# A change to a kernel

A Trainium2 kernel in Tile. Each change is traced through the code before it is run; then its result is given, and at the end why.

## The inputs

From the reference program:

~~~python
kernel_name = 'mk_gnn_resnorm_d1_gnn_r16_0762b3'
~~~

The reference program's inputs, by name, type and shape:

~~~text
x: float32 [512, 768]
src: int32 [16896]
dst: int32 [16896]
L0_gnn_W1: float32 [768, 6144]
L0_gnn_a_src1: float32 [8, 768]
L0_gnn_a_dst1: float32 [8, 768]
L0_gnn_b1: float32 [6144]
L0_gnn_W2: float32 [6144, 768]
L0_gnn_a_src2: float32 [1, 768]
L0_gnn_a_dst2: float32 [1, 768]
L0_gnn_b2: float32 [768]
~~~

## The kernel

This version passes the check below. Parts that the changes do not touch are left out, as marked.

~~~python
from contextlib import ExitStack
import concourse.bass as bass
import concourse.tile as tile
from concourse import mybir
from concourse._compat import with_exitstack
from concourse.masks import make_identity
F32 = mybir.dt.float32
F16 = mybir.dt.float16
BF16 = mybir.dt.bfloat16
I32 = mybir.dt.int32
U16 = mybir.dt.uint16
AF = mybir.ActivationFunctionType
# ... lines 13 to 44 left out
):
    nc = tc.nc
    P = 128
    N, D = x.shape
    H = a_src1.shape[0]
    E = src.shape[0]
    NT = N // P
    DC = D // P
    HALF = D // 2
    EC = E // P
    EH = EC // 2
    HK = DC // 2
    HN = N // 2
    SQ = 32
    L, R = slice(0, HALF), slice(HALF, D)
    assert N == NT * P and NT == 4 and D == DC * P and E == EC * P and EC == 2 * EH and EH <= P
    assert N <= 512 and HALF <= 512 and DC == 2 * HK
    const = ctx.enter_context(tc.tile_pool(name="const", bufs=1))
    keep = ctx.enter_context(tc.tile_pool(name="keep", bufs=1))
    wpool = ctx.enter_context(tc.tile_pool(name="weights", bufs=1))
    hpool = ctx.enter_context(tc.tile_pool(name="hpool", bufs=2))
    small = ctx.enter_context(tc.tile_pool(name="small", bufs=4))
    qpool = ctx.enter_context(tc.tile_pool(name="qpool", bufs=4))
    drows = ctx.enter_context(tc.tile_pool(name="drows", bufs=2, space=bass.MemoryType.DRAM))
# ... lines 69 to 72 left out
    bc = ctx.enter_context(tc.tile_pool(name="bc", bufs=1, space=bass.MemoryType.PSUM))
    mm = counting.enter_context(tc.tile_pool(name="mm0", bufs=3, space=bass.MemoryType.PSUM))
    held = counting.enter_context(tc.tile_pool(name="held", bufs=2, space=bass.MemoryType.PSUM))
    def row_bcast(ap_row):
        return bass.AP(tensor=ap_row.tensor, offset=ap_row.offset, ap=[[0, P], [1, D]])
    idx_i = ohp.tile([EH, 2, 2, P], I32, name="idx_i")
    for j, v in enumerate((dst, src)):
        nc.sync.dma_start(idx_i[:, j], v.rearrange("(r c p) -> c r p", p=P, c=EH))
    def load_x():
        t_ = hpool.tile([P, NT, D], F32, name="hs")
        for t in range(NT):
            nc.sync.dma_start(t_[:, t, :], x[t * P:(t + 1) * P, :])
        return t_
    W1, W2, A = {}, {}, {}
    def load_w(W, h, slot, m):
        t1 = wpool.tile([P, HK, HALF], F32, name=f"{slot}t1")
        upper = m[:HK * P, :].rearrange("(k p) d -> p k d", p=P)
        nc.sync.dma_start(t1, upper[:, :, L])
        nc.gpsimd.dma_start(t1, upper[:, :, R], accum_op=ALU.add)
        rows_ = wpool.tile([P, DC, D], F32, name=f"{slot}r")
        W[h] = [rows_[:, :HK], rows_[:, HK:], t1]
        for k in range(DC):
            nc.sync.dma_start(W[h][k // HK][:, k % HK, :], m[k * P:(k + 1) * P, :])
        def rest():
            nc.gpsimd.dma_start(W[h][0][:, :, R], m[HK * P:, R].rearrange("(k p) d -> p k d", p=P),
                                accum_op=ALU.add)
        return rest
    TH = 2 * P
    def third(rows_, k, n):
        return rows_[:, 2 * k:2 * k + 2, n * TH:(n + 1) * TH]
    def square(t_, j):
        return t_[:, j * 2 * TH:(j + 1) * 2 * TH].rearrange("p (k n) -> p k n", k=2)
    CHUNKS = {"w1": ((0, 3), (2, 5), (1, 4)), "w2": ((0, 1), (2, 3), (4, 5))}
    def add_up(o, i):
        nc.gpsimd.dma_start(o, i, accum_op=ALU.add)
    def thirds_of(m, slot, flat, rows_):
        chunks = CHUNKS[slot]
        def part(k, n):
            lo, hi = chunks[k]
            return m[lo * P:(hi + 1) * P, n * TH:(n + 1) * TH].rearrange("(k p) d -> p k d", p=P)[:, ::hi - lo]
        def load_rows(k):
            for j, c in enumerate(chunks[k]):
                nc.sync.dma_start(rows_[:, 2 * k + j, :], m[c * P:(c + 1) * P, :])
        def load_pairs():
            pair_ = flat(1)
            for j, (p, k0, k1, n) in enumerate((("P13", 0, 2, 2), ("P12", 0, 1, 0))):
                B_[p] = square(pair_, j)
                nc.sync.dma_start(B_[p], part(k0, n))
                add_up(B_[p], part(k1, n))
        def load_four(*names):
            four = flat(4)
            for j, p in enumerate(("P11", "P10")):
                B_[p] = square(four, j)
                if p in names:
                    nc.sync.dma_start(B_[p], part(0, 1))
            add_up(B_["P11"], part(1, 1))
        raw = {(k, n): third(rows_, k, n) for k in range(3) for n in range(3)}
        B_ = dict(P8=raw[0, 2], P9=raw[0, 0], P5=raw[0, 1], P14=raw[2, 1], P4=raw[2, 0], P0=raw[1, 2], P3=raw[2, 2],
                  P7=raw[1, 0], P1=raw[1, 1])
# ... lines 132 to 137 left out
        ops = dict(P2=op("P2", "P12", "P13", ALU.subtract), P6=op("P6", "P14", "P4", ALU.subtract),
                   P4=op("P4", "P13", "P4", ALU.add), P10=op("P10", "P5", "P1", ALU.add), P0=op("P0", "P12", "P0", ALU.add),
                   P1=op("P1", "P6", "P1", ALU.add), P3=op("P3", "P10", "P3", ALU.subtract), P7=op("P7", "P6", "P7", ALU.add))
        return B_, part, load_rows, load_pairs, load_four, ops
    def load_thirds(h):
        tiles = {}
# ... lines 144 to 147 left out
        rows_ = wpool.tile([P, DC, D], F32, name="w2r")
        B_, part, load_rows, load_pairs, load_four, ops = thirds_of(w1[:, h * D:(h + 1) * D], "w2", flat, rows_)
# ... lines 150 to 156 left out
    def load_second(h):
        B_, part, load_rows, load_pairs, load_four, ops = thirds_of(w2[h * D:(h + 1) * D, :], "w1", w1_sums.get, w1_rows)
        def load_rest():
            load_rows(1)
            add_up(B_["P1"], part(1, 2))
            load_rows(2)
            add_up(B_["P14"], part(0, 1))
            add_up(B_["P0"], B_["P12"])
            load_four("P11", "P10")
            add_up(B_["P10"], B_["P1"])
        ops["P7"] = lambda: add_up(B_["P7"], B_["P6"])
        return B_, ops, load_pairs, lambda: load_rows(0), load_rest
    def load_w1(h, slot="w2"):
        return load_w(W1, h, slot, w1[:, h * D:(h + 1) * D])
    def load_w2(h, slot):
        return load_w(W2, h, slot, w2[h * D:(h + 1) * D, :])
    def load_a(h, a_s, a_d):
        A[h] = []
        for name, a in (("a_s", a_s), ("a_d", a_d)):
            v = wpool.tile([P, D], F32, name=name)
            nc.sync.dma_start(v, row_bcast(a))
            A[h].append(v)
    x_sb = hpool.tile([P, NT, D], F32, name="hs")
    w1_rows = wpool.tile([P, DC, D], F32, name="w1r")
    w1_halves = {j: wpool.tile([P, HK, HALF], F32, name=f"w1t{j}") for j in (1, 2, 4)}
# ... lines 182 to 201 left out
    def sums_by_dma(W_, m, slot):
        lo_, hi_, t1_ = W_
        t2, t4 = (w1_halves[j] if slot == "w1" else wpool.tile([P, HK, HALF], F32, name=f"{slot}t{j}") for j in (2, 4))
# ... lines 205 to 208 left out
        return dict(P1=lo_[:, :, L], P2=hi_[:, :, L], P3=hi_[:, :, R], P4=t4, P5=t1_, P6=t2,
                    P7=lo_[:, :, R]), additions
# ... lines 211 to 216 left out
        for _ in range(n):
# ... lines 218 to 297 left out
    absent = keep.tile([P, NT, N], BF16, name="absent")
# ... lines 299 to 304 left out
    def left(aT, s):
        a11, a12 = aT[:, :HK, :HN], aT[:, HK:, :HN]
        a21, a22 = aT[:, :HK, HN:], aT[:, HK:, HN:]
        tt = nc.vector.tensor_tensor
        return dict(P1=a11, P2=a12, P3=s[:, 2], P4=a22, P5=s[:, 0], P6=s[:, 1], P7=a21), [
            lambda: tt(s[:, 0], a21, a22, op=ALU.subtract),
            lambda: tt(s[:, 1], s[:, 0], a11, op=ALU.subtract),
            lambda: tt(a21, a11, a21, op=ALU.subtract),
            lambda: tt(s[:, 2], a12, s[:, 1], op=ALU.add),
        ]
    def right(W_, slot):
        lo, hi, t1 = W_
        b11, t3, b21, b22 = lo[:, :, L], lo[:, :, R], hi[:, :, L], hi[:, :, R]
        t2, t4 = (w1_halves[j] if slot == "w1" else wpool.tile([P, HK, HALF], F32, name=f"{slot}t{j}") for j in (2, 4))
        tt = nc.vector.tensor_tensor
        return dict(P1=b11, P2=b21, P3=b22, P4=t4, P5=t1, P6=t2, P7=t3), [
            lambda: tt(t2, t1, b22, op=ALU.add),
            lambda: tt(t4, t2, b21, op=ALU.add),
        ]
    def product(ps, A_, B_, p, i, start, between=None):
        for k in range(HK):
            if between and k == HK - 1:
                between()
            nc.tensor.matmul(ps[:, :HALF], A_[p][:, k, i * P:(i + 1) * P], B_[p][:, k, :],
                             start=start and k == 0, stop=k == HK - 1, skip_group_check=True)
    HS, AL, BC = {}, {}, {}
    def new_alpha(h):
        AL[h] = (wide[:, h % 2, :NT], small.tile([P, NT], F32, name="al_d"))
    def half_logits(h, t):
        return [lambda al=al, a=a, sign=sign: nc.vector.scalar_tensor_tensor(
            scr, HS[h][:, t, :], sign, a, op0=ALU.mult, op1=ALU.mult, accum_out=al[:, t:t + 1])
            for al, a, sign in zip(AL[h], A[h], (1.0, -1.0))]
    def logits(h, feats, t):
        for al, a, sign in zip(AL[h], A[h], (1.0, -1.0)):
# ... lines 339 to 346 stand in the diff
            def multiply():
                if start:
                    bank[i] = mm.tile([P, 512], F32, name="mm")
                product(bank[i], XA, B_, p, i, start)
            return multiply, lambda: empty(i, bank[i][:, :HALF])
        steps = [
            ("P1", True, lambda i, ps: nc.scalar.copy(hs[:, 2 + i, L], ps)),
            ("P2", False, lambda i, ps: nc.scalar.copy(hs[:, i, L], ps)),
            ("P6", True, lambda i, ps: tt(hs[:, i, R], hs[:, 2 + i, L], ps, op=ALU.add)),
            ("P7", True, lambda i, ps: tt(hs[:, 2 + i, R], hs[:, i, R], ps, op=ALU.add)),
            ("P4", False, lambda i, ps: tt(hs[:, 2 + i, L], hs[:, i, R], ps, op=ALU.add)),
            ("P5", True, lambda i, ps: tt(hs[:, 2 + i, R], ps, hs[:, 2 + i, R], op=ALU.subtract)),
            ("P3", False, lambda i, ps: tt(hs[:, i, R], ps, hs[:, i, R], op=ALU.subtract)),
        ]
        return [pair(p, i, start, empty) for p, start, empty in steps for i in range(2)]
    STEPS = dict(P8=("a", (1, 2), 1.0), P13=("x", (1, 2), -1.0), P9=("b", (1, 0), 1.0), P2=("y", (0, 0), 1.0),
                 P4=("x", (1, 0), 1.0), P12=("y", (1, 0), -1.0), P6=("x", (1, 1), 1.0), P0=("y", (1, 2), 1.0),
# ... lines 364 to 370 stand in the diff
            chain, o, sign = STEPS[p]
            copied = fresh and o not in begun
            begun.add(o)
            def multiply(between=None):
                first = chain not in bank
                if first:
                    bank[chain] = mm.tile([P, 512], F32, name="mm")
                for i in range(2):
                    for k in range(2):
                        if between and i == k == 1:
                            between()
                        nc.tensor.matmul(bank[chain][:, i * TH:(i + 1) * TH], A_[p][:, k, i * P:(i + 1) * P], B_[p][:, k, :],
                                         start=first and i == k == 0, stop=k == 1, skip_group_check=True)
            def empty():
                ps = bank[chain].rearrange("p (i n) -> p i n", i=2)
# ... lines 386 to 393 stand in the diff
                    nc.vector.tensor_tensor(out(o), out(o), ps, op=ALU.add if sign > 0 else ALU.subtract)
            return multiply, empty
        return [step(p) for p in order]
    def project_by_thirds(h, A_, B_):
        HS[h] = hpool.tile([P, NT, D], F32, name="hs")
        new_alpha(h)
# ... lines 400 to 407 stand in the diff
            def multiply(between=None):
                if start:
                    bank[i] = mm.tile([P, 512], F32, name="mm")
                product(bank[i], A_, B_, p, i, start, between)
            def empty():
                a, ps = acc(i), bank[i][:, :HALF]
                if new:
                    nc.vector.tensor_scalar(a, ps, 1.0, None, op0=ALU.mult)
                else:
                    nc.vector.tensor_tensor(a, a, ps, op=ALU.subtract if p == "P7" else ALU.add)
            return multiply, empty
        steps = [
            ("P1", True, lambda i: u2[:, i, :], True),
            ("P2", False, lambda i: h2[:, i, L], False),
            ("P6", True, lambda i: u2[:, i, :], False),
            ("P7", True, lambda i: h2[:, 2 + i, R], False),
            ("P4", False, lambda i: h2[:, 2 + i, L], False),
            ("P5", True, lambda i: h2[:, 2 + i, R], False),
            ("P3", False, lambda i: h2[:, i, R], False),
        ]
        return [pair(p, i, *rest) for p, *rest in steps for i in range(2)]
    def weight_sums():
# ... lines 430 to 434 left out
        B_, additions1 = sums_by_dma(W1[1], w1[:, D:2 * D], "w2")
# ... lines 436 to 438 left out
    b1T = const.tile([P, H * DC], F32, name="b1T")
    nb1T = const.tile([P, H * DC], F32, name="nb1T")
    def counted(t, ps):
        nc.scalar.copy(cnt[:, t, :], ps[:, :N])
        nc.scalar.activation(absent[:, t, :], ps[:, :N], AF.Relu, bias=far, scale=NO_EDGE)
# ... lines 444 to 449 left out
    def first_projection(h, XA, B_, between):
        HS[h] = hs = hpool.tile([P, NT, D], F32, name="hs")
        new_alpha(h)
        bank = {}
        def step(p, over, i, out, op):
            def multiply():
                if over is None:
                    bank[p, i] = (held if p == "P1" else mm).tile([P, 512], F32, name="held" if p == "P1" else "mm")
                else:
                    bank[p, i] = bank[over, i]
                product(bank[p, i], XA, B_, p, i, over is None)
            def empty():
                ps, o = bank[p, i][:, :HALF], out(i)
                if op is None:
                    nc.scalar.copy(o, ps)
                else:
                    nc.vector.tensor_tensor(o, o, ps, op=op)
# ... lines 467 to 476 left out
        def firsts():
            for k in range(HK):
                if k == HK - 1:
                    between()
                for i in range(2):
                    if k == 0:
                        bank["P1", i] = held.tile([P, 512], F32, name="held")
                    nc.tensor.matmul(bank["P1", i][:, :HALF], XA["P1"][:, k, i * P:(i + 1) * P], B_["P1"][:, k, :],
                                     start=k == 0, stop=k == HK - 1, skip_group_check=True)
        items = [step(p, over, i, out, op) for p, over, out, op in steps for i in range(2)]
        for i, multiply in enumerate((firsts, lambda: None)):
# ... lines 488 to 494 left out
    def row_out(h):
        turned = small.tile([P, SQ], F32, name="turned", bufs=1)
        nc.vector.transpose(turned, wide[:, h % 2, :])
        row = drows.tile([NT, P], F32, name="drow")
        for j in range(P // SQ):
            nc.sync.dma_start(row[:, j * SQ:(j + 1) * SQ], turned[j * SQ:j * SQ + NT, :])
        BC[h] = qpool.tile([P, N], F32, name="q")
        r = row[:, :]
        nc.sync.dma_start(BC[h], bass.AP(tensor=r.tensor, offset=r.offset, ap=[[0, P], [1, N]]))
    def lift(h, t):
        q = BC[h] if 0 < h < H and t + 1 == NT else qpool.tile([P, N], F32, name="q")
        nc.scalar.activation(q, BC[h][:, :N], AF.Identity, bias=AL[h][1][:, t:t + 1], scale=-1.0)
        return q
    def leak(q):
        nc.vector.scalar_tensor_tensor(q, q, NEG_SLOPE, q, op0=ALU.mult, op1=ALU.min)
    def rank(q, t):
        nmax = small.tile([P, 1], F32, name="nmax")
        nc.vector.tensor_tensor_reduce(out=q, in0=q, in1=(cnt if folded else absent)[:, t, :], scale=1.0,
                                       scalar=-NO_EDGE / 2 if folded else -NO_EDGE, op0=ALU.add, op1=ALU.min, accum_out=nmax)
        if folded:
            dens[t] = small.tile([P, 1], F32, name="den")
            nc.scalar.activation(q, q, AF.Exp, bias=nmax, scale=-1.0, accum_out=dens[t])
        else:
            nc.scalar.activation(q, q, AF.Exp, bias=nmax, scale=-1.0)
        return q
# ... lines 520 to 523 left out
    def fold_count(t):
        nc.vector.tensor_tensor(cnt[:, t, :], absent[:, t, :], cnt[:, t, :], op=ALU.subtract)
# ... lines 526 to 530 left out
    XA, xsums = left(xT, xS)
# ... lines 532 to 537 left out
    if not general:
# ... lines 539 to 569 left out
        def sources(chunks, between):
# ... lines 571 to 611 left out
        pos, made, quarter, waiting = 0, set(), EC // NT, []
        for n, batch in enumerate(batches):
# ... lines 614 to 616 left out
            sources(kinds(batch, False), waiting)
# ... lines 618 to 623 left out
            while n < len(wants) and pos < wants[n]:
                if pos == wholes:
                    pairs = projection(1, XA, B1)
                    items += [(m, e, False) for m, e in pairs[:4]]
                multiply, empty, on_vector = items[pos]
                multiply()
                if on_vector:
                    waiting.append(empty)
# ... lines 632 to 659 left out
    else:
# ... lines 661 to 676 left out
        for m, e, _ in items:
# ... lines 678 to 681 left out
        pairs = projection(1, XA, B1)
# ... lines 683 to 692 left out
    mm = ctx.enter_context(tc.tile_pool(name="mm", bufs=5, space=bass.MemoryType.PSUM))
    late = ctx.enter_context(tc.tile_pool(name="late", bufs=1))
    h2 = late.tile([P, NT, D], F32, name="h2")
    pass_ = late.tile([P, 2, 2 * TH], F32, name="pass")
    veiled = absent.rearrange("p t n -> p (t n)").bitcast(F32).rearrange("p (j n) -> p j n", j=2)
    passed = [t_[:, j] for t_ in (pass_, veiled) for j in range(2)]
    u2 = pass_.rearrange("p j n -> p (j n)")[:, :2 * HALF].rearrange("p (i n) -> p i n", i=2)
    gT = late.tile([P, DC, N], F32, name="gT")
    gS = late.tile([P, 3, HK, HN], F32, name="gS")
# ... lines 702 to 704 left out
    def weigh(q, t, scale=True):
        if folded:
            den = dens.pop(t)
        else:
            den = small.tile([P, 1], F32, name="den")
            nc.vector.scalar_tensor_tensor(q, q, 1.0, cnt[:, t, :], op0=ALU.mult, op1=ALU.mult,
                                           accum_out=den)
        rden = small.tile([P, 1], F32, name="rden")
        nc.vector.tensor_scalar(rden, den, EPS_DEN, None, op0=ALU.add)
        nc.vector.reciprocal(rden, rden)
        if scale:
            nc.vector.tensor_scalar(q, q, rden, None, op0=ALU.mult)
        return rden
    def turn(q, t):
        ps = tr.tile([P, 512], F32, name="tr")
        for s in range(NT):
            nc.tensor.transpose(ps[:, s * P:(s + 1) * P], q[:, s * P:(s + 1) * P], ident)
        nc.scalar.copy(PT[:, :, t * P:(t + 1) * P], ps[:, :N].rearrange("p (s d) -> p s d", d=P))
    parted = {}
    def turn_out(q, t, rden=None):
        if rden is not None:
            nc.scalar.activation(q, q, AF.Copy, scale=rden)
        apart = pS[:, t].rearrange("p k n -> p (k n)") if t < 3 else work.tile([P, N], F32, name="nr")
        apart = apart.bitcast(U16)
        nc.scalar.copy(apart.rearrange("p (h n) -> p h n", h=2), q.bitcast(U16).rearrange("p (n h) -> p h n", h=2))
        parted[t] = work.tile([P, N], F32, name="zr", bufs=3).bitcast(U16)
        nc.sync.dma_start(parted[t].rearrange("p (j d) -> p j d", d=P), apart, transpose=True)
    def turn_in(t):
        nc.scalar.copy(PT.rearrange("p s n -> p (s n)").bitcast(U16).rearrange("p (s n h) -> p s n h", s=NT, h=2)[
            :, :, t * P:(t + 1) * P, :], parted.pop(t).rearrange("p (h s d) -> p s d h", h=2, s=NT))
    def elu(h, c, z, cols, name, spare=None):
        j = h * DC + c
# ... lines 737 to 739 left out
        nc.scalar.activation(neg, z, AF.Relu, bias=nb1T[:, j:j + 1], scale=-1.0)
        nc.scalar.activation(pos, z, AF.Relu, bias=b1T[:, j:j + 1])
        nc.scalar.activation(neg, neg, AF.Exp, scale=-1.0)
        return lambda: nc.vector.scalar_tensor_tensor(gT[:, c, cols], neg, -1.0, pos, op0=ALU.add, op1=ALU.add)
    def aggregate(h, c):
        ps = mm.tile([P, 512], F32, name="mm")
        for s in range(NT):
            nc.tensor.matmul(ps[:, :N], HS[h][:, s, c * P:(c + 1) * P], PT[:, s, :],
# ... lines 748 to 750 left out
    def left_sums(h):
        hs = HS[h]
        a11, a12, a21, a22 = hs[:, :2, L], hs[:, 2:, L], hs[:, :2, R], hs[:, 2:, R]
        s1, s2, s4 = (gS.rearrange("p a k n -> p a (k n)")[:, j, :].rearrange("p (k n) -> p k n", k=2)
                      for j in range(3))
        tt = nc.vector.tensor_tensor
        return dict(P1=a11, P2=a12, P3=s4, P4=a22, P5=s1, P6=s2, P7=a21), [
            lambda: tt(s1, a21, a22, op=ALU.subtract),
            lambda: tt(s2, s1, a11, op=ALU.subtract),
            lambda: tt(a21, a11, a21, op=ALU.subtract),
            lambda: tt(s4, a12, s2, op=ALU.add),
        ]
    def right_sums():
        b11, b12, b21, b22 = PT[:, :2, near], PT[:, :2, far_], PT[:, 2:, near], PT[:, 2:, far_]
        t1, t2, t4 = pS[:, 0], pS[:, 1], pS[:, 2]
        tt = nc.vector.tensor_tensor
        return dict(P1=b11, P2=b21, P3=b22, P4=t4, P5=t1, P6=t2, P7=b12), [
            lambda: tt(t1, b11, b12, op=ALU.add),
            lambda: tt(t2, t1, b22, op=ALU.add),
# ... lines 770 to 782 stand in the diff
            zr = work.tile([P, N], F32, name="zr", bufs=3)
            bank = {}
            def part(p, over=None):
                if over is None:
                    bank[p] = mm.tile([P, 512], F32, name="mm")
                else:
                    bank[p] = bank[over]
                for k in range(2):
                    nc.tensor.matmul(bank[p][:, :HN], A_[p][:, k, c * P:(c + 1) * P], B_[p][:, k, :],
                                     start=over is None and k == 0, stop=k == 1, skip_group_check=True)
                return bank[p][:, :HN]
            nc.scalar.copy(u, part("P1"))
            if h == c == 0:
                logarithm(slice(1, NT))
            if behind:
                behind = behind[0]()
            tt(u, u, part("P6"), op=ALU.add)
            tt(w, u, part("P7"), op=ALU.add)
# ... lines 801 to 816 stand in the diff
        return behind[0]()
    load_a(1, a_src1[1], a_dst1[1])
    gF, xF = gT.rearrange("p c n -> p (c n)"), xS.rearrange("p a k n -> p (a k n)")
    RELOAD = 5
    stored = xdram.tile([P, RELOAD * 2 * TH], F32, name="xd")
    def x_thirds():
        a = {(i, k): xT[:, 2 * k:2 * k + 2, i * TH:(i + 1) * TH] for i in range(2) for k in range(3)}
        X = dict(P2=a[0, 0], P4=a[1, 2], P0=a[1, 1], P8=a[0, 2], P13=a[0, 1], P9=a[1, 0])
        X.update({p: square(gF, j) for j, p in enumerate(("P7", "P1", "P3", "P14", "P11"))})
        X.update({p: square(xF[:, lo:], 0) for lo, p in ((0, "P10"), (D, "P6"), (D + 2 * TH, "P12"), (D + 4 * TH, "P5"))})
        def op(o, u, v, how):
# ... lines 828 to 831 left out
        early = [op(X["P7"], a[0, 0], a[0, 1], minus), op(X["P1"], X["P7"], a[0, 2], minus),
                 op(X["P6"], a[1, 2], X["P1"], minus), op(X["P3"], a[0, 2], a[0, 0], minus), negative(X["P14"], a[0, 2], a[1, 2]),
                 op(xT[:, :HK, HN:], xT[:, :HK, :HN], xT[:, :HK, HN:], minus), op(X["P11"], a[0, 1], a[1, 1], plus)]
        store = lambda: nc.sync.dma_start(stored, gF[:, :RELOAD * 2 * TH])
        late_ = dict(P10=op(X["P10"], X["P1"], a[1, 1], minus), P8=op(X["P8"], a[1, 0], a[1, 2], minus), P13=negative(X["P13"], a[0, 0], a[1, 2]),
                     P9=op(X["P9"], a[1, 0], a[1, 1], minus), P12=negative(X["P12"], a[0, 0], a[1, 1]),
                     P5=op(X["P5"], X["P10"], X["P8"], plus))
        return X, early, store, late_
    def reload_x():
        nc.sync.dma_start(gF[:, :RELOAD * 2 * TH], stored)
    AA, lsums = left_sums(0)
    BB, rsums = right_sums()
    some_logits = half_logits(1, 2)
    def give(t):
        weigh(q[t], t)
        turn_out(q[t], t)
    done = {n: (lambda n=n: pairs[n][1]()) for n in range(4, 13)}
    beside = {4: [lambda: give(0)], 5: [done[4]], 6: [done[5]], 7: [done[6], lambda: give(1)],
              8: [done[7], lambda: leak(q[3]), lambda: rank(q[3], 3), lambda: turn_in(0)], 9: [lambda: give(2), done[8]],
              10: [lambda: give(3), lambda: turn_in(1), done[9]], 11: [done[10], lsums[0]],
              12: [done[11], lambda: turn_in(2), *lsums[1:3]], 13: [done[12], lambda: turn_in(3), lambda: logarithm(slice(0, 1)), *rsums[:2]]}
    for n in range(4, 14):
        pairs[n][0]()
# ... lines 855 to 864 stand in the diff
    besides = [lsums[3], *some_logits]
# ... lines 866 to 872 stand in the diff
            for j, p in enumerate(names)})
        def op(o, u, v, how):
            return lambda: nc.vector.tensor_tensor(G[o], u, v, op=how)
        def negative(o, u, v):
            return lambda: nc.vector.scalar_tensor_tensor(G[o], u, -1.0, v, op0=ALU.mult, op1=ALU.subtract)
        plus, minus = ALU.add, ALU.subtract
        return G, dict(P8=op("P8", a[1, 0], a[1, 2], minus), P13=negative("P13", a[0, 0], a[1, 2]),
                       P14=negative("P14", a[0, 2], a[1, 2]), P3=op("P3", a[0, 2], a[0, 0], minus),
                       P12=negative("P12", a[0, 0], a[1, 1]), P9=op("P9", a[1, 0], a[1, 1], minus),
                       P7=op("P7", a[0, 0], a[0, 1], minus), P1=op("P1", G["P7"], a[0, 2], minus),
                       P6=op("P6", a[1, 2], G["P1"], minus), P10=op("P10", G["P1"], a[1, 1], minus),
                       P5=op("P5", G["P9"], G["P6"], minus), P11=op("P11", a[0, 1], a[1, 1], plus))
    def attended(k):
        b1_, b2_ = (wpool.tile([P, HK, HALF], F32, name=f"w2t{j}").rearrange("p k n -> p (k n)") for j in (2, 4))
        nc.sync.dma_start(b1_[:, :D], w2[(H - 1) * D + k * P:(H - 1) * D + (k + 1) * P, :])
        nc.sync.dma_start(b2_[:, :D], row_bcast(a_src2[0]))
        for b, cols in ((b2_, L), (b1_, R)):
            nc.sync.dma_start(b[:, D:], row_bcast(a_dst2[0])[:, cols])
        def times(cols, a, sign, out):
            return lambda: nc.vector.scalar_tensor_tensor(
# ... lines 893 to 902 stand in the diff
            A[H] = []
            for j, a in ((2, a_src2[0]), (4, a_dst2[0])):
                v = wpool.tile([P, HK, HALF], F32, name=f"w2t{j}").rearrange("p k n -> p (k n)")[:, :D]
# ... lines 906 to 986 stand in the diff
            AA, sums3 = left_sums(h + 1)
            for n in range(15):
                pairs[n][0]()
                for p in {0: ("P6", "P2"), 1: ("P4",), 4: ("P10",), 5: ("P0",), 6: ("P1",), 9: ("P7",),
                          12: ("P3",)}.get(n, ()):
                    sums[p]()
                if n == 5:
                    BB, rsums_ = right_sums()
                    sums3 += rsums_
                if n in (2, 3, 5, 6, 8, 9, 10):
                    for _ in range(2 if n == 8 else 1):
                        sums3.pop(0)()
                if n in (11, 13):
                    logits(h + 2, HS[h + 2], 2 + (n - 11) // 2)
                if n in in_third:
                    in_third.pop(n)()
                if n in (12, 14):
                    sums2.pop("P2" if n == 12 else "P6")()
# ... lines 1005 to 1011 stand in the diff
            pairs = projection(h + 2, XA, B_)
            for n in range(14):
                pairs[n][0]()
                if n == 0:
                    for f in attend:
                        f()
                if n in (1, 3):
                    sums[n // 2]()
                if n == 1:
                    AA, sums3 = left_sums(h + 1)
                pairs[n][1]()
                if n in (1, 2, 4):
                    turn_in((n + 2) // 2)
                if n == 5:
                    BB, sums3 = right_sums()
                if 1 <= n < 9:
                    sums3.pop(0)()
                if n == 0:
                    XB, early, store, late_ = x_thirds()
                if n in (2, 3, 5, 6, 7, 8, 9):
                    early.pop(0)()
                if n == 9:
                    store()
                if n in (10, 12):
# ... lines 1036 to 1042 stand in the diff
            B2, sums2 = right(W2[H - 1], "w1")
    xr = load_x()
    b2_bc = w1_rows[:, 0, :]
    nc.sync.dma_start(b2_bc, row_bcast(b2))
    AL[H] = (al2[:, 0, :], al2[:, 1, :])
    GA, gsums = left(gT, gS)
    nc.vector.tensor_tensor(V[:, :, 1], V[:, :, 1], V2, op=ALU.add)
    finish = []
    parts = [(h2[:, 2 + i, L], i, ALU.add) for i in range(2)] + [
        (h2[:, j + i, R], i, ALU.subtract) for j in (2, 0) for i in range(2)]
    def fold(parts):
        for part, i, op in parts:
            nc.vector.tensor_tensor(part, part, u2[:, i, :], op=op)
    for c in range(DC):
        finish.append(aggregate(H - 1, c))
        if c:
            finish.pop(0)()
        if 0 < c < 5:
            logits(H, h2, c - 1)
        if c in (2, 4):
            sums2.pop(0)()
# ... lines 1064 to 1069 left out
    pairs = second(GA, B2)
    pairs[0][0]()
    for c in range(4):
        add_rows(V[:, c, :], gT[:, c, :], c, every, True, c == 3)
    pairs[1][0]()
    pairs[0][1]()
    finish.pop(0)()
# ... lines 1077 to 1086 left out
    BC[H] = bc.tile([P, 512], F32, name="bc")
# ... lines 1088 to 1100 left out
        (m0, e0), (m1, e1) = pairs[2 * n:2 * n + 2]
# ... lines 1102 to 1127 left out
    y = hpool.tile([P, NT, D], F32, name="hs")
# ... lines 1129 to 1162 left out
def kernel(**inputs):
# ... lines 1164 to 1169 left out
    arrays, args = {}, []
    for name in _INS:
        a = _np.ascontiguousarray(inputs[name])
        arrays[f"in_{name}_dram"] = a
        args.append(nc.dram_tensor(f"in_{name}_dram", a.shape, _mybir.dt.from_np(a.dtype), kind="ExternalInput").ap())
    for i, (shape, dtype) in enumerate(_OUTS):
        dt = _mybir.dt.from_np(_np.dtype(dtype))
        args.append(nc.dram_tensor(f"out_{i}_dram", shape, dt, kind="ExternalOutput").ap())
# ... lines 1178 to 1182 left out
~~~

## The check

Each version is built for the chip and then run in the instruction-level simulator with its race detector on. The run must end, and the outputs must be finite and agree with the reference within bounds. A version can fail by a data race, a semaphore race, a deadlock, NaN or inf, wrong values, a read of memory that it has not written, or a refusal by the build. The simulator fills memory that was never written with NaN and refuses most reads of bytes that still belong to an earlier tile. Tile gives a tile its slot at its first write; tiles of one tag take their slots in the order in which the code first writes them, while other ready work may be reordered; a deadlock over slots is found when the kernel is built. The race detector takes semaphore waits and drains, with what follows from them, as order. Queue order serves between TensorE's matmuls and transposes, except in the row-tile case below; on another engine it does not order a compute instruction's write after an earlier compute instruction's read, whatever the distance. It also counts as data races, when nothing orders them, two engines on one PSUM bank and 32-partition quadrant, reads included; two matmuls from different row tiles of one tiling mode into one bank and quadrant; and two Pool instructions in which different Q7 cores both read or both write the same 16 partitions, the cores being counted from each operand's start partition. A wait on an engine's compute instruction covers its earlier compute instructions. Most reads of SBUF or PSUM bytes last written under another tensor's name are refused, padding included.

## Change 1, to the kernel above

~~~diff
--- before.py
+++ after.py
@@ -339,8 +339,10 @@
             nc.vector.scalar_tensor_tensor(scr, feats[:, t, :], sign, a, op0=ALU.mult,
                                            op1=ALU.mult, accum_out=al[:, t:t + 1])
     def projection(h, XA, B_):
-        HS[h] = hs = hpool.tile([P, NT, D], F32, name="hs")
+        HS[h] = hpool.tile([P, NT, D], F32, name="hs")
         new_alpha(h)
+        return by_halves(HS[h], XA, B_)
+    def by_halves(hs, XA, B_):
         bank = {}
         tt = nc.vector.tensor_tensor
         def pair(p, i, start, empty):
@@ -364,7 +366,7 @@
                  P1=("z", (0, 1), -1.0), P10=("y", (1, 1), -1.0), P5=("z", (1, 1), 1.0), P14=("x", (0, 1), -1.0),
                  P11=("y", (0, 1), 1.0), P7=("x", (0, 0), -1.0), P3=("y", (0, 2), -1.0))
     def by_thirds(dest, A_, B_, order, fresh, by_dma=()):
-        bank, begun = {}, set()
+        bank, begun, free = {}, set(), list(passed)
         def out(o):
             return dest[:, 2 * o[0]:2 * o[0] + 2, o[1] * TH:(o[1] + 1) * TH]
         def step(p):
@@ -386,8 +388,8 @@
                 if copied:
                     nc.scalar.activation(out(o), ps, AF.Copy, scale=sign)
                 elif o in by_dma:
-                    passed.append(passed.pop(0))
-                    part = passed[-1].rearrange("p (i n) -> p i n", i=2)
+                    free.append(free.pop(0))
+                    part = free[-1].rearrange("p (i n) -> p i n", i=2)
                     nc.scalar.activation(part, ps, AF.Copy, scale=sign)
                     nc.gpsimd.dma_start(out(o), part, accum_op=ALU.add)
                 else:
@@ -400,8 +402,8 @@
         return by_thirds(HS[h], A_, B_, ("P8", "P13", "P9", "P2", "P4", "P12", "P6", "P0", "P1", "P10", "P5", "P14", "P11", "P7", "P3"),
                          True)
     def second_by_thirds(h, A_, B_):
-        return by_thirds(h2, A_, B_, ("P8", "P13", "P2", "P4", "P12", "P9", "P6", "P0", "P1", "P10", "P5", "P14", "P11", "P7", "P3"),
-                         h == 0, ((0, 0), (0, 1), (0, 2)))
+        return by_thirds(h2, A_, B_, ("P13", "P2", "P8", "P4", "P12", "P9", "P6", "P0", "P1", "P14", "P10", "P5", "P11", "P7", "P3"),
+                         False, ((1, 2), (0, 0), (0, 2)) if h + 2 < H else ((1, 2),))
     def second(A_, B_):
         bank = {}
         def pair(p, i, start, acc, new):
@@ -770,13 +772,12 @@
             lambda: tt(b12, b12, b22, op=ALU.add),
             lambda: tt(t4, t2, b21, op=ALU.add),
         ]
-    def mixed(h, A_, B_, fill, ends):
+    def mixed(h, A_, B_, fill, ends=()):
         tt = nc.vector.tensor_tensor
         behind = []
-        def some(n):
-            for f in fill[:n]:
+        def some(c, j):
+            for f in fill[c][j]:
                 f()
-            del fill[:n]
         for c in range(HK):
             u = work.tile([P, HN], F32, name="u")
             w = work.tile([P, HN], F32, name="w")
@@ -801,16 +802,16 @@
             for f in behind[:1]:
                 f()
             near_l = elu(h, c, part("P2", over="P1"), near, "l")
-            some(1)
+            some(c, 0)
             tt(zr[:, far_], part("P5"), w, op=ALU.subtract)
-            for f in behind[1:] + ends[:1] * (c == HK - 1):
+            for f in behind[1:] + list(ends[:1]) * (c == HK - 1):
                 f()
             tt(zr[:, near], u, part("P4", over="P7"), op=ALU.add)
             near_l()
-            for f in ends[1:] * (c == HK - 1):
+            for f in list(ends[1:]) * (c == HK - 1):
                 f()
             tt(u, part("P3", over="P5"), u, op=ALU.subtract)
-            some(-(-len(fill) // (2 * (HK - c) - 1)))
+            some(c, 1)
             def others(c=c, u=u, zr=zr):
                 return [elu(h, HK + c, zr, slice(0, N), "r", spare=zr), elu(h, c, u, far_, "l", spare=u)]
             behind = [others]
@@ -855,10 +856,8 @@
         for f in beside[n]:
             f()
         if n == 10:
-            B2, sums2, load_pairs, load_first, load_rest = load_second(0)
-            load_pairs()
-            load_first()
-            load_rest()
+            load_w2(0, "w1")()
+            B2, pending = right(W2[0], "w1")
     pairs[13][1]()
     for f in rsums[2:]:
         f()
@@ -866,7 +865,7 @@
     def g_thirds(h):
         a = {(i, k): gT[:, c::HK, i * TH:(i + 1) * TH] for i in range(2) for k, c in enumerate((0, 2, 1))}
         hs, gs = HS[h].rearrange("p t n -> p (t n)"), gS.rearrange("p j k n -> p (j k n)")
-        ends = absent.rearrange("p t n -> p (t n)").bitcast(F32) if h else pass_.rearrange("p j n -> p (j n)")
+        ends = absent.rearrange("p t n -> p (t n)").bitcast(F32)
         G = dict(P2=a[0, 0], P4=a[1, 2], P0=a[1, 1])
         G.update({p: square(t_, j) for t_, names in (
             (ends, ("P8", "P13")), (gs, ("P12", "P9", "P7", "P1")), (hs, ("P14", "P3", "P6", "P10", "P5", "P11")))
@@ -893,10 +892,18 @@
                 scr[:, cols], b1_[:, cols], sign, a, op0=ALU.mult, op1=ALU.mult, accum_out=out[:, k:k + 1])
         return [times(slice(0, D), b2_[:, :D], 1.0, V[:, :, 0]), times(L, b2_[:, D:], -1.0, V[:, :, 1]),
                 times(R, b1_[:, D:], -1.0, V2)]
-    behind, in_second, in_third = [sums2.pop("P2")], [], {}
+    behind, in_second, in_third = [], [], {}
     attend = []
+    def score(t):
+        q[t] = lift(h + 1, t)
+    def scored(t):
+        leak(q[t])
+        rank(q[t], t)
+    def out_by_dma(t):
+        turn_out(q[t], t, weigh(q[t], t, scale=False))
     for h in range(H - 1):
         last = h + 2 == H
+        q = {}
         if 0 < h and not last:
             B3, rest_of_thirds, sums = load_thirds(h + 2)
         elif h:
@@ -906,81 +913,122 @@
                 nc.sync.dma_start(v, row_bcast(a))
                 A[H].append(v)
             last_sum = load_w2(H - 1, "w2")
-        G, gsums = g_thirds(h)
         halves = [half_logits(h + 1, t) for t in ((0, 1) if h else (0, 1, 3))]
-        besides[2:2] = [s_ for s_, _ in halves] + [lambda: row_out(h + 1)]
-        finish = mixed(h, AA, BB, besides + [d_ for _, d_ in halves] + behind, [gsums[p] for p in ("P8", "P13")])
-        besides, behind = [], []
+        sources, targets = zip(*halves)
+        row = [lambda: row_out(h + 1)]
         if h == 0:
+            GA, gsums = left(gT, gS)
+            finish = mixed(0, AA, BB, [[besides[:1], [besides[1], sources[0]]], [[sources[1]], [sources[2]] + row],
+                                       [besides[2:], list(targets)]])
             load_w1(2)()
-        if not last:
-            load_a(h + 2, a_src1[h + 2], a_dst1[h + 2])
-            attend = attended(h)
-        pairs = second_by_thirds(h, G, B2)
-        q = {}
-        def score(t):
-            q[t] = lift(h + 1, t)
-        def scored(t):
-            leak(q[t])
-            rank(q[t], t)
-        def out_by_dma(t):
-            turn_out(q[t], t, weigh(q[t], t, scale=False))
-        def sum_up(*names):
-            return [gsums[p] for p in names]
-        def of_b(*names):
-            return [sums2.pop(p) for p in names if p in sums2]
-        def at(f, *args):
-            return [lambda: f(*args)]
-        plan = {0: of_b("P6") + sum_up("P14") + finish[:1], 1: of_b("P4") + finish[1:] + sum_up("P12"), 2: sum_up("P9", "P7"),
-                3: sum_up("P1") + of_b("P1") + at(score, 0), 4: sum_up("P6"), 5: at(scored, 0) + at(score, 1), 6: sum_up("P3"),
-                7: at(scored, 1) + at(score, 2), 8: sum_up("P10", "P5"), 9: at(scored, 2) + at(score, 3),
-                10: sum_up("P11"), 11: at(scored, 3) + of_b("P3")}
-        behind_it = {1: of_b("P7")}
-        def also(n, *what):
-            plan[n] = plan.get(n, []) + list(what)
-        if h == 0:
-            for t, n in enumerate((2, 4, 6, 8)):
-                also(n, *at(fold_count, t))
-        for n, f in zip((3, 6), in_second):
-            also(n, f)
-        if 0 < h and not last:
-            for n, f in zip((6, 12, 12), attend):
+            load_a(2, a_src1[2], a_dst1[2])
+            attend = attended(0)
+            pairs = by_halves(h2, GA, B2)
+            for m, _ in pairs[:2]:
+                m()
+            pairs[0][1]()
+            for f in finish:
+                f()
+            gsums[0]()
+            pairs[1][1]()
+            gsums[1]()
+            pending[0]()
+            pairs[2][0]()
+            gsums[2]()
+            pairs[3][0]()
+            gsums[3]()
+            pending[1]()
+            pairs[2][1]()
+            pairs[3][1]()
+            fold_count(0)
+            score(0)
+            for n in range(2, 7):
+                (m0, e0), (m1, e1) = pairs[2 * n:2 * n + 2]
+                m0()
+                m1()
+                if n < 6:
+                    scored(n - 2)
+                if n < 5:
+                    score(n - 1)
+                if n == 6:
+                    turn_in(0)
+                    out_by_dma(2)
+                e0()
+                if 3 < n < 6:
+                    out_by_dma(n - 4)
+                if n == 6:
+                    out_by_dma(3)
+                    B2, sums2, load_pairs, load_first, load_rest = load_second(1)
+                    load_pairs()
+                    load_first()
+                    load_rest()
+                e1()
+                if n < 5:
+                    fold_count(n - 1)
+        else:
+            G, gsums = g_thirds(h)
+            def of_b(*names):
+                return [sums2.pop(p) for p in names if p in sums2]
+            amid = [[], of_b("P6", "P2"), behind] if h == 1 else [of_b("P1"), [], of_b("P4")]
+            finish = mixed(h, AA, BB, [[[sources[0]], [sources[1]] + amid[0]], [row, [targets[0]] + amid[1]], [amid[2], [targets[1]]]],
+                           [gsums[p] for p in ("P13", "P8")])
+            behind = []
+            if not last:
+                load_a(h + 2, a_src1[h + 2], a_dst1[h + 2])
+                attend = attended(h)
+            pairs = second_by_thirds(h, G, B2)
+            def sum_up(*names):
+                return [gsums[p] for p in names]
+            def at(f, *args):
+                return [lambda: f(*args)]
+            plan = {0: of_b("P6") + sum_up("P14") + finish[:1], 1: finish[1:] + of_b("P4") + sum_up("P12"), 2: sum_up("P9", "P7"),
+                    3: sum_up("P1") + at(score, 0), 4: sum_up("P6"), 5: at(scored, 0) + at(score, 1), 6: of_b("P1") + sum_up("P10"),
+                    7: at(scored, 1) + at(score, 2), 8: sum_up("P5") + of_b("P3"), 9: at(scored, 2) + at(score, 3),
+                    10: sum_up("P11"), 11: at(scored, 3), 12: [], 13: sum_up("P3")}
+            if h > 1:
+                plan[0][1:1] = [plan[13].pop()]
+            behind_it = {1: of_b("P7")}
+            def also(n, *what):
+                plan[n] = plan.get(n, []) + list(what)
+            for n, f in zip((8, 10), in_second):
                 also(n, f)
-        for n, (multiply, empty) in enumerate(pairs):
-            if last and n == 14:
-                turn(q[2], 2)
-                weigh(q[3], 3)
-                multiply(lambda: turn(q[3], 3))
-                turn_in(1)
-            else:
-                multiply()
-            for f in plan.get(n, []):
-                f()
-            if last and n in (7, 9, 11):
-                weigh(q[(n - 7) // 2], (n - 7) // 2)
-                if n < 11:
-                    turn_out(q[(n - 7) // 2], (n - 7) // 2)
-            if last and n == 12:
-                turn_in(0)
-            if not last and n == 13:
-                turn_in(0)
-            empty()
-            for f in behind_it.get(n, []):
-                f()
-            if last:
-                continue
-            if n in (7, 9, 11, 13):
-                out_by_dma((n - 7) // 2)
-            if n == 5:
-                B2, sums2, load_pairs, load_first, load_rest = load_second(h + 1)
-                load_pairs()
-            if n == 13:
-                if 0 < h:
+            if not last:
+                for f in attend:
+                    also(13, f)
+            for n, (multiply, empty) in enumerate(pairs):
+                if last and n == 14:
+                    turn(q[2], 2)
+                    multiply(lambda: turn(q[3], 3))
+                else:
+                    multiply()
+                for f in plan.get(n, []):
+                    f()
+                if last and n in (7, 9, 11):
+                    weigh(q[(n - 7) // 2], (n - 7) // 2)
+                    if n < 11:
+                        turn_out(q[(n - 7) // 2], (n - 7) // 2)
+                if last and n > 11:
+                    if n < 14:
+                        turn_in(n - 12)
+                    if n == 13:
+                        weigh(q[3], 3)
+                empty()
+                if not last and n == 13:
+                    turn_in(0)
+                for f in behind_it.get(n, []):
+                    f()
+                if last:
+                    continue
+                if n in (7, 9, 11, 14):
+                    out_by_dma(min(n - 7, 6) // 2)
+                if n == 5:
+                    B2, sums2, load_pairs, load_first, load_rest = load_second(h + 1)
+                    load_pairs()
+                if n == 14:
                     rest_of_thirds()
                     reload_x()
-                load_first()
-            if n == 14:
-                load_rest()
+                    load_first()
+                    load_rest()
         in_second = []
         if 0 < h and not last:
             pairs = project_by_thirds(h + 2, XB, B3)
@@ -1005,7 +1053,6 @@
                 pairs[n][1]()
                 if n in (1, 2, 4):
                     turn_in((n + 2) // 2)
-            behind = [sums2.pop("P4"), sums2.pop("P1")]
             assert not sums3
         elif not last:
             B_, sums = right(W1[h + 2], "w2")
@@ -1036,7 +1083,7 @@
                     logits(h + 2, HS[h + 2], 2 + (n - 10) // 2)
                 if n == 13:
                     late_["P10"]()
-                    behind = [sums2.pop("P6"), sums2.pop("P2"), late_["P8"]]
+                    behind = [late_["P8"]]
                     in_second, in_third = [late_["P13"], late_["P9"]], {2: late_["P12"], 7: late_["P5"]}
         else:
             last_sum()
~~~

### Trace

1. The diff in order.
- `projection` is split and its body becomes `by_halves(hs, XA, B_)`, which uses tag "mm".
- `by_thirds` rotates a local `free` copy of `passed` (two halves of `pass_`, two of `veiled`).
- `second_by_thirds` has a new order, `False` for `fresh`, and another `by_dma` set.
- `mixed` takes `fill[c][j]`.
- At n == 10 `load_second(0)` becomes `load_w2(0, "w1")()` plus `right(W2[0], "w1")`: tags "w1t1" and "w1r", views `w1_halves`.
- `g_thirds` always takes `ends` from `absent`.
- The head loop has a separate h == 0 branch that uses `left(gT, gS)` and `by_halves(h2, GA, B2)`. The else branch keeps thirds with a changed plan.
- `behind` no longer carries popped `sums2` entries.

2. `by_halves`. The question is whether h2 is read before it is written. Steps run P1 (copies to h2[:, 2+i, L]), P2 (copies to h2[:, i, L]), P6 (writes h2[:, i, R] from h2[:, 2+i, L]), P7 (writes h2[:, 2+i, R]). All four quarters are written before a read, and by_thirds with `fresh` False then adds to written h2. `tt` and `bank` are both local to the new function. This closes.

3. Fill lists in `mixed` at h = 0. `besides = [lsums[3], *some_logits]` has 3 entries and `halves` has 3 pairs. HK is 3, since HK is DC // 2 and DC = 6. The list given has three pairs, indexed [c][0] and [c][1], so all indices exist. `row_out(1)` comes at c = 1, slot 1, after `sources` 0, 1 and 3 and `besides[1]`, which is column 2's source. All four columns of `wide` for head 1 are therefore written first if columns 0, 1, 3 and 2 are the set: they are. `targets` at c = 2 precede `score(0)`, which reads AL[1][1]. This closes too.

4. `free` rotation at h = 1, if by_dma is ((1,2),(0,0),(0,2)). STEPS gives P2 -> (0,0), P8 -> (1,2), P0 -> (1,2), P7 -> (0,0), P3 -> (0,2). The parts are pass_0, pass_1, veiled_0, veiled_1, pass_0. `ends` in `absent` holds P8 at veiled_0 and P13 at veiled_1. P8's matmul is third in the order and P13's first, both before P0 and P7 empty, so the operands are spent, and Tile tracks the overlap as one tile `absent`. `fold_count(0..3)` reads `absent` in head 0, before `g_thirds(1)` writes it. No fault here.

5. The weights. `load_w2(0, "w1")` calls `load_w(W2, 0, "w1", ...)`, whose lines are `t1 = wpool.tile([P, HK, HALF], F32, name=f"{slot}t1")` and `rows_ = wpool.tile([P, DC, D], F32, name=f"{slot}r")`. With slot "w1" these are new tiles named "w1t1" and "w1r". `wpool` has bufs=1. Tiles already exist under those names: `w1_rows = wpool.tile([P, DC, D], F32, name="w1r")` and `w1_halves[1]`, named "w1t1". The name serves as the tag in this code: "hs" tiles from several variables share hpool's 2 slots, and `load_thirds` and `load_w` share "w2r". So the new rows need the sole "w1r" slot, which `w1_rows` holds once written.

6. Is `w1_rows` finished by then? `load_second(h)` passes `w1_rows` and `w1_sums.get` by name to `thirds_of`, with `load_rows(k)` writing `rows_[:, 2 * k + j, :]`. The new code at n == 6 of head 0 runs `load_second(1)`, `load_first()` and `load_rest()`, which write the old handle. Later heads do so again, and after the loop `b2_bc = w1_rows[:, 0, :]` is written by DMA. None of the printed lines after the n == 10 call rebinds `w1_rows`. The removed text used `load_second(0)` in that place, so it kept one "w1r" tile throughout; the surviving last-head call is `load_w2(H - 1, "w2")`, which uses the other slot, and `right(..., "w1")` takes only `w1_halves` views. The new call is thus the only printed one after `w1_rows` that asks for a second "w1r" tile.

7. Which way does it go: are bytes overwritten, or does the slot wait? A release of a tile depends on all its accessors, and here those accessors include writes and matmul reads traced later. The slot of `w1_rows` therefore frees only after head 1's thirds and the b2 load and its reads. The new tile's first write, `nc.sync.dma_start(W[h][k // HK][:, k % HK, :], m[...])` for k = 0, waits for that release.

8. Does the old tile's last use depend on the new tile? Head 0's `pairs = by_halves(h2, GA, B2)` has matmuls that read B2["P1"] = lo[:, :, L], a view of the new "w1r". They write "mm" tiles. Head 1's thirds matmuls read `raw` views of `w1_rows` and write later "mm" tiles. Tiles of one tag are first written in code order, so head 1's "mm" tiles come after head 0's. Head 0's wait for the new rows. Also, head 1's empties add into h2, which head 0's empties wrote. So: new rows wait for release of `w1_rows`; the release waits for head 1's matmuls; these wait for head 0's matmuls; these wait for the new rows. This is a closed cycle with no schedule that avoids it.

9. The "w1t1" tile repeats this if `w1_sums` is views of `w1_halves`: its definition is left out, so that part is not relied on. It does not matter, since "w1r" alone closes the cycle. It is also no case of stale bytes: the second tile never gets the slot.

10. Other places, briefly. `of_b` skips names already popped. `scored`, `score` and `out_by_dma` read `q` at call time, and `q = {}` is set per head. `pending` has two entries, and two are used. `attended(0)` uses "w2t2" and "w2t4", tags of the other slot.

11. Weighing: steps 2 to 4 closed. Steps 5 to 8 give a slot cycle on "w1r" that is certain on every schedule and is met at build, before any value is computed. The forecast is a deadlock over the single slot, found when the kernel is built.

Verdict before the run: it deadlocks (chance of passing: 8 in 100).

### Result

The version deadlocked.

~~~text
DeadlockException: Deadlock detected!
Tile w1t1_1040 (needed by I-1041, InstDMACopy from kernel.py::90) is waiting for a slot of tag 'w1t1' (without tag= or offset=, a tile's tag is its name) of pool 'weights' (bufs=1); all of that tag's slots are held by w1t1_103.
If the tiles on a line above must be live at the same time, raise bufs= for their tag or give some of them another tag.
  line 1225, in kernel: with _tile.TileContext(nc) as tc:
~~~

## Trying a fix

Steps 5 to 8 found this cycle for "w1r"; the message shows it on the tag step 9 left open: w1t1_1040, needed by the DMA at kernel.py::90, waits for w1t1_103. `load_w` must reuse both tiles for slot "w1", as `right` already does.

~~~diff
--- before.py
+++ after.py
@@ -86,9 +86,9 @@
     W1, W2, A = {}, {}, {}
     def load_w(W, h, slot, m):
-        t1 = wpool.tile([P, HK, HALF], F32, name=f"{slot}t1")
+        t1 = w1_halves[1] if slot == "w1" else wpool.tile([P, HK, HALF], F32, name=f"{slot}t1")
         upper = m[:HK * P, :].rearrange("(k p) d -> p k d", p=P)
         nc.sync.dma_start(t1, upper[:, :, L])
         nc.gpsimd.dma_start(t1, upper[:, :, R], accum_op=ALU.add)
-        rows_ = wpool.tile([P, DC, D], F32, name=f"{slot}r")
+        rows_ = w1_rows if slot == "w1" else wpool.tile([P, DC, D], F32, name=f"{slot}r")
         W[h] = [rows_[:, :HK], rows_[:, HK:], t1]
         for k in range(DC):
~~~

With slot "w1" no second tile is asked for, so the loads wait for earlier accesses to the same bytes, not for a slot, and head 1's `load_second(1)` waits for head 0's matmuls. Shapes match and no space is added. The remaining risk is a fault in the new h == 0 branch that the deadlock hid, such as a slot order or the folded counts; the printed order of sums and empties appears sound. Chance of passing: 77 in 100.

The patched version passed the check.

The run confirms that the second tiles asked for by `load_w` held the fault and that nothing else in the change fails the check; the patched version was not run on a chip. The patch cures it and gives up no part of the change. The two edits were not run apart, so the run does not show that "w1r" alone deadlocks. "as `right` already does" is too wide: `right` reuses `w1_halves` 2 and 4, not these two tiles; and "must" is too strong, since rebinding the old handles was not tried.

## Why change 1 failed

A tag has `bufs` slots, and without `tag=` or `offset=` the name is the tag; a further tile of a full tag waits until a tile that holds one of its slots has had its last traced use. The message states the first half. The rule bites because the old handles are still used after the new call. For `w1_rows` these uses are printed; for `w1_halves[1]` they are inferred, through `w1_sums`, whose definition is left out. Before the change `load_second(0)` stood there and wrote through the handles already made, so no second slot was asked for.

On a chip. The build stops while the instructions are being ordered, so no program exists and nothing reaches a chip.

The trace in hindsight. Step 5 decided it: it found both duplicate names at `bufs=1`, and steps 7 and 8 closed the cycle. The message reports the tile that `load_w` writes first; step 9 set that one aside because the definition of `w1_sums` is left out. The `w1r` cycle followed in step 8 stands by the printed code; it was not reported, and the patched version changes that line too.

Step 4 is false in its list of the products that go by DMA and in "The parts are pass_0, pass_1, veiled_0, veiled_1, pass_0." It leaves out `P13=("x", (1, 2), -1.0)`, which is first in the order and also has an output in `by_dma`. With it there are six: P13 takes pass_0, P2 pass_1, P8 veiled_0, P0 veiled_1, P7 pass_0 and P3 pass_1. The conclusion holds, since P8's own matmul has read veiled_0 before its `empty` writes there, and P13's matmul is long before P0's `empty` writes veiled_1.

To carry over. When a load helper that allocates by name is called with a new slot prefix, check whether tiles of those names already fill the tag's `bufs` slots in that pool and whether their old handles are used later.
